# Attention tail of the main loop: double-buffered probs-times-values result in PSUM, and a later slot for the residual and statistics steps

A Trainium2 kernel in raw Bass, reviewed for correctness before it was run.

## The reference

~~~python
import numpy as np
import jax
import jax.numpy as jnp
def _softmax(x, axis=-1):
    return jax.nn.softmax(x, axis=axis)
def _gelu(x):
    return jax.nn.gelu(x, approximate=True)
def _silu(x):
    return jax.nn.silu(x)
def _sigmoid(x):
    return jax.nn.sigmoid(x)
def _layernorm(x, axis=-1, eps=1e-05):
    m = jnp.mean(x, axis=axis, keepdims=True)
    v = jnp.var(x, axis=axis, keepdims=True)
    return (x - m) / jnp.sqrt(v + eps)
def _scatter_add(tgt, idx, src, axis=0):
    return tgt.at[idx].add(src)
def _segment_sum(src, seg, n):
    return jax.ops.segment_sum(src, seg, n)
kernel_name = 'mk_seq_postln_d1_jaxref_r8_2afdf5'
def setup_inputs(seed: int=0):
    np.random.seed(seed)
    _w = jnp.asarray
    def _L0_attn_setup():
        import jax, jax.numpy as jnp
        import numpy as np
        WINDOW = 4
        TOPK = 8
        key = jax.random.key(seed)
        ks = jax.random.split(key, 14)
        B, N, D = (4, 256, 128)
        s = 0.02
        w = lambda k_, shp: jax.random.normal(k_, shp, jnp.float32) * s
        return {'mu': jax.random.normal(ks[0], (B, N, D), jnp.float32), 'Wq': w(ks[1], (D, D)), 'bq': jnp.zeros((D,), jnp.float32), 'Wk': w(ks[2], (D, D)), 'bk': jnp.zeros((D,), jnp.float32), 'Wv': w(ks[3], (D, D)), 'bv': jnp.zeros((D,), jnp.float32), 'Wm1': w(ks[4], (2 * D, D)), 'bm1': jnp.zeros((D,), jnp.float32), 'Wm2': w(ks[5], (D, D)), 'bm2': jnp.zeros((D,), jnp.float32), 'Wo': w(ks[6], (2 * D, D)), 'bo': jnp.zeros((D,), jnp.float32)}
    _L0_attn_in = _L0_attn_setup()
    def _L0_ffn_setup():
        import jax, jax.numpy as jnp
        import numpy as np
        DIM = 128
        HIDDEN = 256
        N_EXPERTS = 8
        TOP_K = 2
        EPS = 1e-06
        def rms_norm(x, scale, eps=EPS):
            ms = jnp.mean(jnp.square(x.astype(jnp.float32)), axis=-1, keepdims=True)
            s = scale.astype(jnp.float32) * jax.lax.rsqrt(ms + eps)
            return x * s.astype(x.dtype)
        def moe_linear(xf, ids, W):
            E = W.shape[0]
            out = jnp.zeros((xf.shape[0], W.shape[1]), dtype=xf.dtype)
            for e in range(E):
                out = out + jnp.where((ids == e)[:, None], xf @ W[e].T, 0.0)
            return out
        key = jax.random.key(seed)
        k1, k2, k3, k4 = jax.random.split(key, 4)
        x = jax.random.normal(k1, (4, 512, DIM), dtype=jnp.float32)
        norm_scale = jnp.ones((DIM,), dtype=jnp.float32)
        w_router = jax.random.normal(k2, (N_EXPERTS, DIM), dtype=jnp.float32) / np.sqrt(DIM)
        lim_up = np.sqrt(6.0 / (DIM + 2 * HIDDEN))
        w_up = jax.random.uniform(k3, (N_EXPERTS, 2 * HIDDEN, DIM), dtype=jnp.float32, minval=-lim_up, maxval=lim_up)
        lim_dn = np.sqrt(6.0 / (HIDDEN + DIM))
        w_down = jax.random.uniform(k4, (N_EXPERTS, DIM, HIDDEN), dtype=jnp.float32, minval=-lim_dn, maxval=lim_dn)
        return {'x': x, 'norm_scale': norm_scale, 'w_router': w_router, 'w_up': w_up, 'w_down': w_down}
    _L0_ffn_in = _L0_ffn_setup()
    _d = {'L0_attn_mu': _L0_attn_in['mu'], 'L0_attn_Wq': _L0_attn_in['Wq'], 'L0_attn_bq': _L0_attn_in['bq'], 'L0_attn_Wk': _L0_attn_in['Wk'], 'L0_attn_bk': _L0_attn_in['bk'], 'L0_attn_Wv': _L0_attn_in['Wv'], 'L0_attn_bv': _L0_attn_in['bv'], 'L0_attn_Wm1': _L0_attn_in['Wm1'], 'L0_attn_bm1': _L0_attn_in['bm1'], 'L0_attn_Wm2': _L0_attn_in['Wm2'], 'L0_attn_bm2': _L0_attn_in['bm2'], 'L0_attn_Wo': _L0_attn_in['Wo'], 'L0_attn_bo': _L0_attn_in['bo'], 'L0_ffn_norm_scale': _L0_ffn_in['norm_scale'], 'L0_ffn_w_router': _L0_ffn_in['w_router'], 'L0_ffn_w_up': _L0_ffn_in['w_up'], 'L0_ffn_w_down': _L0_ffn_in['w_down']}
    _x0 = _d['L0_attn_mu']
    _d['L0_attn_mu'] = jax.random.normal(jax.random.fold_in(jax.random.key(seed), 1), (4, 1024, 128), dtype=_x0.dtype)
    del _x0
    return _d
def reference(L0_attn_mu, L0_attn_Wq, L0_attn_bq, L0_attn_Wk, L0_attn_bk, L0_attn_Wv, L0_attn_bv, L0_attn_Wm1, L0_attn_bm1, L0_attn_Wm2, L0_attn_bm2, L0_attn_Wo, L0_attn_bo, L0_ffn_norm_scale, L0_ffn_w_router, L0_ffn_w_up, L0_ffn_w_down):
    def _L0_attn_ref(mu, Wq, bq, Wk, bk, Wv, bv, Wm1, bm1, Wm2, bm2, Wo, bo):
        import jax, jax.numpy as jnp
        import numpy as np
        WINDOW = 4
        TOPK = 8
        B, N, D = mu.shape
        padded = jnp.pad(mu, ((0, 0), (WINDOW, 0), (0, 0)))
        neighbors = jnp.stack([padded[:, WINDOW - w:WINDOW - w + N, :] for w in range(1, WINDOW + 1)], axis=2)
        self_exp = jnp.broadcast_to(mu[:, :, None, :], neighbors.shape)
        h = jnp.concatenate([self_exp, neighbors], axis=-1)
        h = jax.nn.silu(h @ Wm1 + bm1) @ Wm2 + bm2
        local_msgs = h.mean(axis=2)
        q = mu @ Wq + bq
        k = mu @ Wk + bk
        v = mu @ Wv + bv
        scores = jnp.einsum('bnd,bmd->bnm', q, k) / np.sqrt(D).astype(np.float32)
        causal_mask = jnp.triu(jnp.ones((N, N), dtype=bool), k=1)
        scores = jnp.where(causal_mask[None], -jnp.inf, scores)
        if N > TOPK:
            topk_v, topk_i = jax.lax.top_k(scores, TOPK)
            bi = jnp.arange(B)[:, None, None]
            ni = jnp.arange(N)[None, :, None]
            sparse = jnp.full_like(scores, -jnp.inf).at[bi, ni, topk_i].set(topk_v)
            attn = jax.nn.softmax(sparse, axis=-1)
        else:
            attn = jax.nn.softmax(scores, axis=-1)
        glob = jnp.einsum('bnm,bmd->bnd', attn, v)
        return jnp.concatenate([local_msgs, glob], axis=-1) @ Wo + bo
    def _L0_ffn_ref(x, norm_scale, w_router, w_up, w_down):
        import jax, jax.numpy as jnp
        import numpy as np
        DIM = 128
        HIDDEN = 256
        N_EXPERTS = 8
        TOP_K = 2
        EPS = 1e-06
        def rms_norm(x, scale, eps=EPS):
            ms = jnp.mean(jnp.square(x.astype(jnp.float32)), axis=-1, keepdims=True)
            s = scale.astype(jnp.float32) * jax.lax.rsqrt(ms + eps)
            return x * s.astype(x.dtype)
        def moe_linear(xf, ids, W):
            E = W.shape[0]
            out = jnp.zeros((xf.shape[0], W.shape[1]), dtype=xf.dtype)
            for e in range(E):
                out = out + jnp.where((ids == e)[:, None], xf @ W[e].T, 0.0)
            return out
        B, S, D = x.shape
        skip = x
        xn = rms_norm(x, norm_scale)
        scores = (xn @ w_router.T).astype(jnp.float32)
        scores_topk, idx = jax.lax.top_k(scores, TOP_K)
        weights = jax.nn.softmax(scores_topk, axis=-1)
        xf = jnp.broadcast_to(xn[..., None, :], (B, S, TOP_K, D)).reshape(-1, D)
        ids = idx.reshape(-1)
        up = moe_linear(xf, ids, w_up)
        u, gate = jnp.split(up, 2, axis=-1)
        h = u * jax.nn.silu(gate)
        down = moe_linear(h, ids, w_down)
        down = down.reshape(B, S, TOP_K, D)
        out = jnp.sum(down * weights[..., None].astype(down.dtype), axis=-2)
        return out + skip
    x = L0_attn_mu
    x = _layernorm(x + _L0_attn_ref(x, L0_attn_Wq, L0_attn_bq, L0_attn_Wk, L0_attn_bk, L0_attn_Wv, L0_attn_bv, L0_attn_Wm1, L0_attn_bm1, L0_attn_Wm2, L0_attn_bm2, L0_attn_Wo, L0_attn_bo), axis=-1)
    x = _layernorm(x + _L0_ffn_ref(x, L0_ffn_norm_scale, L0_ffn_w_router, L0_ffn_w_up, L0_ffn_w_down), axis=-1)
    return x
_drawn_inputs = setup_inputs
def setup_inputs(seed=0):
    import zlib
    import numpy as np
    out = dict(_drawn_inputs(seed))
    spreads = {'L0_attn_bq': (0.0, 1.269),
     'L0_attn_bk': (0.0, 2.0),
     'L0_attn_bv': (0.0, 0.356),
     'L0_attn_bm1': (0.0, 0.8),
     'L0_attn_bm2': (0.0, 0.367),
     'L0_attn_bo': (0.0, 0.1),
     'L0_ffn_norm_scale': (1.0, 0.2)}
    factors = {'L0_attn_Wm1': 7.197, 'L0_attn_Wm2': 6.308, 'L0_attn_Wq': 3.725, 'L0_attn_Wv': 2.674}
    for name, (base, spread) in spreads.items():
        noise = np.random.default_rng([zlib.crc32(name.encode()), seed]).standard_normal(out[name].shape)
        drawn = base * np.exp(spread * noise) if base else spread * noise
        out[name] = jnp.asarray(drawn.astype(out[name].dtype))
    for name, factor in factors.items():
        out[name] = (out[name] * factor).astype(out[name].dtype)
    return out
~~~

## The kernel before

This version passed the check below.

Parts that the change does not touch are left out, as marked.

~~~python
import numpy as np
import concourse.bass as bass
from concourse import mybir
from contextlib import ExitStack
P = 128
B, N, D = 4, 1024, 128
T = B * N
TILES = T // P
BT = N // P
WINDOW = 4
TOPK = 8
EXPERTS, HIDDEN = 8, 256
CH = 512
CHUNKS = T // CH
CT = CH // P
G = 4
NG = TILES // G
LN_EPS, RMS_EPS = 1e-5, 1e-6
SCALE = float(1.0 / np.sqrt(D))
MASKED = -1e30
TAKEN = -3e38
CAP = T + P
ROW = D + 3
PAIRS = 2 * T
FTILES = PAIRS // P + EXPERTS - 1
RING = 16
OCTET = 8
DIGITS = 6
AHEAD = 2
WORDS = -(-(RING + AHEAD) // DIGITS)
EARLY = 6
FIRST = 2 * RING
assert FIRST <= EARLY * G * 2 - EXPERTS + 1
WHOLE = FTILES // RING * RING
TURNS = -(-FTILES // RING)
LOOKED = (TURNS - 1) * RING + WORDS * DIGITS
TABLE = (TURNS + 1) * RING
SLOTS = 4
NOWHERE = 1 << 20
ORDER = ([(0, i) for i in range(BT)]
         + [(s, i) for k in range(BT) for s, i in ((1, BT - 1 - k), (2, k))]
         + [(3, i) for k in range(BT // 2) for i in (BT - 1 - k, k)])
def build(nc, io):
    F32, BF16 = mybir.dt.float32, mybir.dt.bfloat16
    I32, U32 = mybir.dt.int32, mybir.dt.uint32
    ALU = mybir.AluOpType
    ACT = mybir.ActivationFunctionType
    X = mybir.AxisListType.X
    ctx = ExitStack()
    with ctx:
        def sb(name, shape, dt=F32):
            return ctx.enter_context(nc.sbuf_tensor(name, shape, dt))
        def sem(name):
            return ctx.enter_context(nc.semaphore(name))
        buckets = nc.dram_tensor("buckets", [EXPERTS * CAP, ROW], F32, kind="Internal").ap()
        ydram = nc.dram_tensor("expert_out", [PAIRS, D], F32, kind="Internal").ap()
        wq = sb("wq", [P, D]); wk = sb("wk", [P, D])
        wm1 = sb("wm1", [P, 2, D])
        wo = sb("wo", [P, 2, D])
        wvT = sb("wvT", [P, D]); wm2T = sb("wm2T", [P, D])
        cols = sb("cols", [P, 4])
        reps = sb("reps", [P, 3, P])
        ident = sb("ident", [P, P])
        cbf = sb("cbf", [P, 4, P], BF16)
        ebase = sb("ebase", [P, G * EXPERTS], BF16)
        iota8 = sb("iota8", [P, EXPERTS])
        dsts = sb("dsts", [P, TILES, 2], I32)
        tiota = sb("tiota", [1, TABLE])
        pow8 = sb("pow8", [1, DIGITS])
        epsc = sb("epsc", [P, 2])
        wvo = sb("wvo", [P, D]); w2o = sb("w2o", [P, D]); bias_bc = sb("bias_bc", [P, D])
        wr = sb("wr", [P, EXPERTS])
        wup = sb("wup", [P, EXPERTS * 2 * HIDDEN])
        wdn = sb("wdn", [P, EXPERTS * HIDDEN])
        xres = sb("xres", [P, TILES, D])
        qT = sb("qT", [P, T]); kT = sb("kT", [P, T]); vp = sb("vp", [P, TILES * D])
        xTc = sb("xTc", [P, 2, CH])
        cb = sb("cb", [P, WINDOW + N])
        pre = sb("pre", [P, WINDOW, CH]); sil = sb("sil", [P, WINDOW, CH])
        sum2 = sb("sum2", [P, 2, CH]); locT = sb("locT", [P, 2, CH])
        ex = sb("ex", [P, 3, N])
        pr = sb("pr", [P, 3, N])
        top = sb("top", [P, 2, 8]); nbias = sb("nbias", [P, 2]); e8 = sb("e8", [P, 2, 8])
        lsum = sb("lsum", [P, 2]); rl = sb("rl", [P, 2])
        pT = sb("pT", [P, 2, CH])
        stats = sb("stats", [P, 2, 6])
        mv = sb("mv", [P, SLOTS, G, 2]); vv = sb("vv", [P, G, 2]); lnv = sb("lnv", [P, G, 2])
        r0 = sb("r0", [P, G, 2]); rsq = sb("rsq", [P, G, 2]); rh = sb("rh", [P, G, 2])
        rstd = sb("rstd", [P, G, 2]); rrs = sb("rrs", [P, G])
        rstd2 = sb("rstd2", [P, SLOTS, G]); nmr = sb("nmr", [P, SLOTS, G])
        xnT = sb("xnT", [P, G * P])
        rows = sb("rows", [P, SLOTS, G, 2, ROW])
        sc = sb("sc", [P, G, EXPERTS])
        r8 = sb("r8", [P, G, 8]); ri = sb("ri", [P, G, 8], U32)
        idxf = sb("idxf", [P, G, 2]); oh = sb("oh", [P, 2, G, EXPERTS])
        chosen = sb("chosen", [P, G, EXPERTS], BF16)
        count = sb("count", [P, EXPERTS]); countb = sb("countb", [P, EXPERTS], BF16)
        cred = sb("cred", [P, EXPERTS])
        sdif = sb("sdif", [P, G]); edif = sb("edif", [P, G]); eden = sb("eden", [P, G])
        rk = sb("rk", [P, G * EXPERTS]); rko = sb("rko", [P, 2, G, EXPERTS])
        posf = sb("posf", [P, 2, G]); posi = sb("posi", [P, SLOTS, 2, G], I32)
        total = sb("total", [P, EXPERTS]); ntf = sb("ntf", [1, EXPERTS])
        totali = sb("totali", [1, EXPERTS], I32); nti = sb("nti", [1, EXPERTS], I32)
        zero8 = sb("zero8", [1, EXPERTS]); sums = sb("sums", [1, EXPERTS]); taken = sb("taken", [1, EXPERTS])
        left = sb("left", [1, EXPERTS]); start0 = sb("start0", [1, 1]); ends = sb("ends", [1, EXPERTS])
        past = sb("past", [1, TABLE, EXPERTS]); step8 = sb("step8", [1, EXPERTS])
        pstep = sb("pstep", [1, TABLE, EXPERTS])
        tef = sb("tef", [1, TABLE]); rowf = sb("rowf", [1, TABLE]); rowg = sb("rowg", [1, TABLE])
        rowlim = sb("rowlim", [1, 1])
        tew = sb("tew", [1, TURNS, WORDS, DIGITS]); packf = sb("packf", [1, TURNS, WORDS])
        pack = sb("pack", [1, TURNS, WORDS], I32)
        rowi = sb("rowi", [1, TABLE], I32)
        pad = sb("pad", [P, ROW])
        xg = sb("xg", [P, RING, ROW]); xgT = sb("xgT", [P, 2, P])
# ... lines 115 to 121 left out
        PS = ctx.enter_context(nc.psum_tensor("PS", [P, 8, 512], F32))
# ... lines 123 to 136 left out
        S_pvg = sem("probs_T_used")
        S_rl = sem("recip_sum_made"); S_y = sem("y_made"); S_st = sem("stats_made"); S_mv = sem("mean_var_made")
        S_ln = sem("ln_var_made"); S_rs = sem("rstd_made"); S_xn = sem("xn_made")
        S_xnt = sem("xn_transposed"); S_xns = sem("xn_T_stored"); S_rt = sem("router_made"); S_rts = sem("router_stored")
# ... lines 141 to 152 left out
        S_ys = [sem(f"y_scattered{i}") for i in range(RING)]
        S_ya = [sem(f"y_fetched{i}") for i in range(NG)]
        S_f1 = sem("choices_added"); S_f3 = sem("final_stats"); S_f4 = sem("final_mean_var")
        S_vv = sem("variance_biased"); S_n1 = sem("rstd_squared"); S_n2 = sem("rstd_error_made"); S_n3 = sem("rstd_refined")
# ... lines 157 to 159 left out
        WLOADS, CLOADS = 9, 8
        def group(u, back, slack=0):
            for late, groups in ((slack, range(NG - TIGHT)), (0, range(NG - TIGHT, NG - 1)), (-1, range(NG - 1, NG))):
                g, r = divmod(u - back - late, G)
                if r == 0 and g in groups:
                    return g
            return None
        def tile_of(u):
            return ORDER[u][0] * BT + ORDER[u][1]
        def settled(engine):
            engine.sem_inc(S_passed, 1)
        W = [(i + 1) * P for _, i in ORDER]
        LAX = 1
        TIGHT = 2
        TOTAL_STEP = EARLY * G + 8
        STEPS = TILES + 7
        QUADS = [-(-w // CH) for w in W]
        QUADS_BEFORE = [sum(QUADS[:u]) for u in range(TILES + 1)]
        ALLSCAT = NG // SLOTS * G * 2 * 16
        @block.sync
        def _(sp):
# ... lines 181 to 225 left out
            y1 = ydram[T:2 * T, :].rearrange("(g t p) n -> g p t n", t=G, p=P)
            for g in range(NG):
                sp.dma_start(ya[:, g * CH:(g + 1) * CH].rearrange("p (t n) -> p t n", n=D), y0[g]).then_inc(S_ya[g], 16)
                sp.dma_start(yb[:, g * CH:(g + 1) * CH].rearrange("p (t n) -> p t n", n=D), y1[g]).then_inc(S_ya[g], 16)
            out = io["out"].rearrange("(g t p) n -> g p t n", t=G, p=P)
            for g in range(NG):
                sp.wait_ge(S_f7, g + 1)
                sp.dma_start(out[g], yb[:, g * CH:(g + 1) * CH].rearrange("p (t n) -> p t n", n=D)).then_inc(S_out, 16)
            sp.wait_ge(S_out, 16 * NG)
        @block.tensor
        def _(pe):
            mm = nc.tensor.matmul
            pe.wait_ge(S_w, 16 * WLOADS)
            mm(PS[:, 6, 0:D], wvT[:], wo[:, 1, :], start=True, stop=True)
            mm(PS[:, 6, D:2 * D], wm2T[:], wo[:, 0, :], start=True, stop=True)
            mm(PS[:, 6, 2 * D:3 * D], reps[:, 0, :], wo[:, 0, :], start=True, stop=False)
            mm(PS[:, 6, 2 * D:3 * D], reps[:, 1, :], wo[:, 1, :], start=False, stop=False)
            mm(PS[:, 6, 2 * D:3 * D], ident[:], reps[:, 2, :], start=False, stop=True).then_inc(S_fold, 1)
            def project(c, h, b):
                pe.wait_ge(S_xT[h], b * 16 + 16)
                for bank, w, made, stored in ((3, wm1[:, 1, :], S_cc, S_cs), (2, wm1[:, 0, :], S_a, S_pre),
                                              (0, wq[:], S_q, S_qs), (1, wk[:], S_k, S_ks)):
                    if not (isinstance(c, int) and c == 0):
                        pe.wait_ge(stored, c)
                    mm(PS[:, bank, :], w, xTc[:, h, :], start=True, stop=True).then_inc(made, 1)
                if isinstance(c, int) and c == 0:
                    pe.wait_ge(S_foldc, 3)
                else:
                    pe.wait_ge(S_vs, c)
                for j in range(CT):
                    last = mm(PS[:, 4, j * D:(j + 1) * D], xTc[:, h, j * P:(j + 1) * P], wvo[:], start=True, stop=True)
                last.then_inc(S_v, 1)
            def local(c, h):
                pe.wait_ge(S_loc, c + 1)
                pe.wait_ge(S_base, c + 1)
                for j in range(CT):
                    last = mm(PS[:, 7, j * D:(j + 1) * D], locT[:, h, j * P:(j + 1) * P], w2o[:], start=True, stop=True)
                last.then_inc(S_l, 1)
            project(0, 0, 0)
            project(1, 1, 0)
            with pe.Fori(0, B - 1) as b:
                project(b * 2 + 2, 0, b + 1)
                local(b * 2, 0)
                project(b * 2 + 3, 1, b + 1)
                local(b * 2 + 1, 1)
            pe.wait_ge(S_c, 16 * CLOADS)
            for s in (S_qs, S_ks, S_pre, S_cs, S_vs):
                pe.wait_ge(s, CHUNKS)
            def scores(u):
                (seq, i), w = ORDER[u], W[u]
                if u >= 2:
                    pe.wait_ge(S_ex, u - 1)
                for c0 in range(0, w, CH):
                    n = min(CH, w - c0)
                    mm(score(u % 2, w)[:, c0:c0 + n], qT[:, seq * N + i * P:seq * N + i * P + P],
                       kT[:, seq * N + c0:seq * N + c0 + n], start=True, stop=c0 + n < w)
                mm(score(u % 2, w)[:, i * P:w], cbf[:, 0, :], cbf[:, 1, :], start=False, stop=True).then_inc(S_sc, 1)
            def attend(u):
                (seq, i), slot = ORDER[u], u % 3
                pe.wait_ge(S_pr, u + 1)
                for g in range(QUADS[u]):
                    q = QUADS_BEFORE[u] + g
                    if q >= 2:
                        pe.wait_ge(S_ts, q - 1)
                    for m in range(g * CT, min((g + 1) * CT, i + 1)):
                        last = nc.tensor.transpose(PS[:, 4 + q % 2, (m - g * CT) * P:(m - g * CT + 1) * P],
                                                   pr[:, slot, m * P:(m + 1) * P], ident[:])
                    last.then_inc(S_tp, 1)
                for g in range(QUADS[u]):
                    q = QUADS_BEFORE[u] + g
                    pe.wait_ge(S_ts, q + 1)
                    if g == 0 and u >= 1:
                        pe.wait_ge(S_y, u)
                    for m in range(g * CT, min((g + 1) * CT, i + 1)):
                        last = mm(PS[:, 6, 0:D], pT[:, q % 2, (m - g * CT) * P:(m - g * CT + 1) * P],
                                  vp[:, seq * N + m * D:seq * N + (m + 1) * D], start=m == 0, stop=m == i)
                    last.then_inc(S_pv, 1)
            def turn_xn(g):
                pe.wait_ge(S_xn, (g + 1) * G)
                if g == 0:
                    pe.wait_ge(S_base, CHUNKS + 1)
                else:
                    pe.wait_ge(S_rks, g)
                for t in range(G):
                    last = nc.tensor.transpose(PS[:, 7, t * P:(t + 1) * P], rows[:, g % SLOTS, t, 0, 0:D], ident[:])
                last.then_inc(S_xnt, 1)
            def route(g):
                if g == 0:
                    pe.wait_ge(S_wrs, 1)
                pe.wait_ge(S_xns, g + 1)
                for t in range(G):
                    last = mm(PS[:, 7, t * EXPERTS:(t + 1) * EXPERTS], xnT[:, t * P:(t + 1) * P], wr[:], start=True, stop=True)
                last.then_inc(S_rt, 1)
            def rank(g):
                pe.wait_ge(S_rts, g + 1)
                pe.wait_ge(S_ch, g + 1)
                if g == EARLY:
                    pe.wait_ge(S_tots, 1)
                if g >= 1:
                    pe.wait_ge(S_cb, g + 1)
                r = PS[:, 7, 0:G * EXPERTS]
                mm(r, cbf[:, 2, :], chosen[:].rearrange("p t e -> p (t e)"), start=True, stop=False)
                mm(r, cbf[:, 0, :], ebase[:], start=False, stop=False)
                for j in range(G - 1):
                    k = G - 1 - j
                    mm(r[:, (j + 1) * EXPERTS:], cbf[:, 3, :], chosen[:, j:j + 1, :].broadcast_to([P, k, EXPERTS]),
                       start=False, stop=False, skip_group_check=True)
                mm(r, cbf[:, 3, :], countb[:].unsqueeze(1).broadcast_to([P, G, EXPERTS]),
                   start=False, stop=True).then_inc(S_rk, 1)
            def totals(part):
                groups = (EARLY, NG)[part]
                pe.wait_ge(S_cb, groups + 1)
                if part == 0:
                    pe.wait_ge(S_rts, groups + 1)
                else:
                    pe.wait_ge(S_rks, groups)
                mm(PS[:, 7, 0:EXPERTS], cbf[:, 3, :], countb[:], start=True, stop=True).then_inc(S_tot, 1)
            pe.wait_ge(S_cb, 1)
            scores(0)
            scores(1)
            local(CHUNKS - 2, 0)
            for u in range(STEPS):
                if u == 1:
                    local(CHUNKS - 1, 1)
                if u + 2 < TILES:
                    scores(u + 2)
                if (g := group(u, 8)) is not None:
                    route(g)
                if u < TILES:
                    attend(u)
                if (g := group(u, 7)) is not None:
                    turn_xn(g)
                if u == TOTAL_STEP:
                    totals(0)
                if (g := group(u, 9, LAX)) is not None:
                    rank(g)
            totals(1)
# ... lines 363 to 366 left out
            def turn_rows(j, r, turn):
                pe.wait_ge(S_g[r % RING], turn * 16 + 16 * (r // RING) + 16)
                if not (isinstance(j, int) and j == 0):
                    pe.wait_ge(S_gs, j)
                nc.tensor.transpose(PS[:, 0, 0:P], xg[:, r % RING, 0:D], ident[:]).then_inc(S_gt, 1)
# ... lines 372 to 377 left out
            def gate(j, r, e):
                pe.wait_ge(S_gs, j + 1)
                if not (isinstance(j, int) and j == 0):
                    pe.wait_ge(S_si, j)
                mm(PS[:, 1, 0:HIDDEN], xgT[:, r % 2, :], wup[:, bass.ds(e * (2 * HIDDEN) + HIDDEN, HIDDEN)],
                   start=True, stop=True).then_inc(S_up, 1)
            def up(j, r, e):
                if not (isinstance(j, int) and j == 0):
                    pe.wait_ge(S_h, j)
                mm(PS[:, 2, 0:HIDDEN], xgT[:, r % 2, :], wup[:, bass.ds(e * (2 * HIDDEN), HIDDEN)],
                   start=True, stop=True).then_inc(S_uu, 1)
            def turn_h(j, r):
# ... lines 390 to 392 left out
                for k in range(2):
                    last = nc.tensor.transpose(PS[:, 3, k * P:(k + 1) * P], hh[:, r % 2, k * P:(k + 1) * P], ident[:])
                last.then_inc(S_ht, 1)
            def down(j, r, e):
                pe.wait_ge(S_hs, j + 1)
                pe.wait_ge(S_yo, j + 1)
                for k in range(2):
                    last = mm(PS[:, 4, 0:D], hT[:, r % 2, k * P:(k + 1) * P],
                              wdn[:, bass.ds(e * HIDDEN + k * D, D)], start=k == 0, stop=k == 1)
                last.then_inc(S_dn, 1)
            first = experts(0)
            turn_rows(0, 0, 0)
# ... lines 405 to 432 left out
        def _(act):
# ... lines 434 to 467 left out
            def exps(u):
# ... lines 469 to 473 left out
                if u >= 2:
                    act.wait_ge(S_rl, u - 1)
                ac(e8[:, slot, :], top[:, slot, :], ACT.Exp, bias=nbias[:, slot:slot + 1], scale=SCALE,
                   accum_out=lsum[:, slot:slot + 1]).then_inc(S_ls, 1)
            def store_probs(u):
                for g in range(QUADS[u]):
# ... lines 480 to 482 left out
                    if q >= 2:
                        act.wait_ge(S_pv, q - 1)
                    ac(pT[:, q % 2, 0:n], PS[:, 4 + q % 2, 0:n], ACT.Copy).then_inc(S_ts, 1)
            def first_rstd(g):
                act.wait_ge(S_vv, g + 1)
# ... lines 488 to 577 left out
            def final_norm(g):
                act.wait_ge(S_m4, g + 1)
                for t in range(G):
                    at = slice((g * G + t) * D, (g * G + t + 1) * D)
                    last = ac(yb[:, at], ya[:, at], ACT.Identity, bias=nm2[:, g % 2, t:t + 1], scale=rs2[:, g % 2, t:t + 1])
                last.then_inc(S_f7, 1)
            for g in range(NG):
                act.wait_ge(S_l2, g + 1)
                ac(ln2[:, g % 2, :], vv2[:, g % 2, :], ACT.Ln).then_inc(S_f5, 1)
                act.wait_ge(S_f5, g + 1)
                ac(r02[:, g % 2, :], ln2[:, g % 2, :], ACT.Exp, scale=-0.5).then_inc(S_f6, 1)
                if g >= 1:
                    final_norm(g - 1)
            final_norm(NG - 1)
        @block.vector
        def _(dve):
            ve = nc.vector
            ts, tt, stt = ve.tensor_scalar, ve.tensor_tensor, ve.scalar_tensor_tensor
            ve.memset(count[:], 0.0)
            ve.memset(zero8[:], 0.0)
# ... lines 598 to 604 left out
            def preact(c, h):
                dve.wait_ge(S_a, c + 1)
                dve.wait_ge(S_cs, c + 1)
                if not (isinstance(c, int) and c == 0):
                    dve.wait_ge(S_sil, c)
                a = PS[:, 2, :].unsqueeze(1).broadcast_to([P, WINDOW, CH])
# ... lines 611 to 614 left out
            def basis(c, b, h):
                dve.wait_ge(S_l, c + 1)
                v = xres[:, bass.ds(b * BT + h * CT, CT), :].rearrange("p t n -> p (t n)")
                tt(v, PS[:, 7, :], v, ALU.add).then_inc(S_base, 1)
            def store_v(c, b, h):
                dve.wait_ge(S_v, c + 1)
                tt(vp[:, bass.ds(b * N + h * CH, CH)].rearrange("p (t n) -> p t n", n=D), PS[:, 4, :].rearrange("p (t n) -> p t n", n=D),
                   bias_bc[:].unsqueeze(1).broadcast_to([P, CT, D]), ALU.add).then_inc(S_vs, 1)
            preact(0, 0)
            dve.wait_ge(S_foldc, 3)
            store_v(0, 0, 0)
            preact(1, 1)
            store_v(1, 0, 1)
            dve.wait_ge(S_x, 16)
            with dve.Fori(0, B - 1) as b:
                preact(b * 2 + 2, 0)
                store_v(b * 2 + 2, b + 1, 0)
                basis(b * 2, b, 0)
                preact(b * 2 + 3, 1)
                store_v(b * 2 + 3, b + 1, 1)
                basis(b * 2 + 1, b, 1)
            dve.wait_ge(S_c, 16 * CLOADS)
            def top8(u):
                s = u % 2
                dve.wait_ge(S_sc, u + 1)
                if u >= 2:
                    dve.wait_ge(S_ls, u - 1)
                ve.max(top[:, s, :], score(s, W[u])).then_inc(S_top, 1)
            def take8(u):
                s = u % 2
                dve.wait_ge(S_top, u + 1)
                if u >= 3:
                    dve.wait_ge(S_tp, QUADS_BEFORE[u - 2])
                ve.match_replace(pr[:, u % 3, 0:W[u]], top[:, s, :], score(s, W[u]), TAKEN).then_inc(S_mt, 1)
                ts(nbias[:, s:s + 1], top[:, s, 0:1], -SCALE, None, ALU.mult).then_inc(S_nb, 1)
            def probs(u):
                w, s = W[u], u % 3
                dve.wait_ge(S_mt, u + 1)
                dve.wait_ge(S_ex, u + 1)
                stt(pr[:, s, 0:w], pr[:, s, 0:w], TAKEN / 2, ex[:, s, 0:w], ALU.is_lt, ALU.mult).then_inc(S_pr, 1)
            def recip_sum(u):
                dve.wait_ge(S_ls, u + 1)
                ve.reciprocal(rl[:, u % 2:u % 2 + 1], lsum[:, u % 2:u % 2 + 1]).then_inc(S_rl, 1)
            def residual(u):
                dve.wait_ge(S_rl, u + 1)
                dve.wait_ge(S_pv, QUADS_BEFORE[u + 1])
                stt(xres[:, tile_of(u), :], PS[:, 6, 0:D], rl[:, u % 2:u % 2 + 1], xres[:, tile_of(u), :],
                    ALU.mult, ALU.add).then_inc(S_y, 1)
            def tile_stats(u):
                dve.wait_ge(S_y, u + 1)
                ve.bn_stats(stats[:, u % 2, :], xres[:, tile_of(u), :]).then_inc(S_st, 1)
            def mean_var(u):
                dve.wait_ge(S_st, u + 1)
                if u >= SLOTS * G:
                    dve.wait_ge(S_nm, u // G - SLOTS + 1)
                ve.bn_aggr(mv[:, u // G % SLOTS, u % G, :], stats[:, u % 2, :]).then_inc(S_mv, 1)
            def variances(g):
                dve.wait_ge(S_mv, (g + 1) * G)
                ts(vv[:, :, 0], mv[:, g % SLOTS, :, 1], LN_EPS, None, ALU.add)
                ts(vv[:, :, 1], mv[:, g % SLOTS, :, 1], 1.0 + RMS_EPS, RMS_EPS * LN_EPS, ALU.mult, ALU.add).then_inc(S_vv, 1)
            def newton1(g):
                dve.wait_ge(S_rs, g + 1)
                tt(rsq[:], r0[:], r0[:], ALU.mult).then_inc(S_n1, 1)
            def newton2(g):
                dve.wait_ge(S_n1, g + 1)
                stt(rh[:], rsq[:], -0.5, vv[:], ALU.mult, ALU.mult).then_inc(S_n2, 1)
            def newton3(g):
                dve.wait_ge(S_n2, g + 1)
                if g >= 1:
                    dve.wait_ge(S_sk, g)
                stt(rstd[:], rh[:], 1.5, r0[:], ALU.add, ALU.mult).then_inc(S_n3, 1)
            def scale_and_shift(g):
                dve.wait_ge(S_n3, g + 1)
                if g >= SLOTS:
                    dve.wait_ge(S_xn, (g - SLOTS + 1) * G)
                ve.tensor_copy(rstd2[:, g % SLOTS], rstd[:, :, 1])
                stt(nmr[:, g % SLOTS], mv[:, g % SLOTS, :, 0], -1.0, rstd[:, :, 1], ALU.mult, ALU.mult).then_inc(S_nm, 1)
                ve.reciprocal(rrs[:], rstd[:, :, 1]).then_inc(S_rr, 1)
            def skip_share(g):
                dve.wait_ge(S_rr, g + 1)
                if g >= SLOTS:
                    dve.wait_ge(S_scat[g % SLOTS], g // SLOTS * (G * 2 * 16))
                stt(rows[:, g % SLOTS, :, 0, D + 2], rstd[:, :, 0], 2.0, rrs[:], ALU.mult, ALU.mult).then_inc(S_sk, 1)
            def rank_experts(g):
                dve.wait_ge(S_rts, g + 1)
                for t in range(G):
                    last = ve.max(r8[:, t, :], sc[:, t, :])
                last.then_inc(S_r8, 1)
            def name_experts(g):
                dve.wait_ge(S_r8, g + 1)
                tt(sdif[:], r8[:, :, 1], r8[:, :, 0], ALU.subtract).then_inc(S_sd, 1)
                for t in range(G):
                    last = ve.max_index(ri[:, t, :], r8[:, t, :], sc[:, t, :])
                last.then_inc(S_ri, 1)
            def float_names(g):
                dve.wait_ge(S_ri, g + 1)
                ve.tensor_copy(idxf[:], ri[:, :, 0:2]).then_inc(S_id, 1)
            def onehots(g):
                dve.wait_ge(S_id, g + 1)
                for k in range(2):
                    last = tt(oh[:, k], iota8[:].unsqueeze(1).broadcast_to([P, G, EXPERTS]),
                              idxf[:, :, k:k + 1].broadcast_to([P, G, EXPERTS]), ALU.is_equal)
                last.then_inc(S_oh, 1)
            def choices(g):
                dve.wait_ge(S_oh, g + 1)
# ... lines 720 to 723 left out
            def weight0(g):
                dve.wait_ge(S_en, g + 1)
                ve.reciprocal(rows[:, g % SLOTS, :, 0, D + 1], eden[:]).then_inc(S_w0, 1)
            def weight1(g):
                dve.wait_ge(S_w0, g + 1)
# ... lines 729 to 753 left out
            def tiles_of(lo, hi):
# ... lines 755 to 759 left out
                step(ve.tensor_reduce(rowf[:, lo:hi], pstep[:, 0:n, 0:EXPERTS - 1], X, ALU.add))
                step(stt(rowg[:, lo:hi], tiota[:, 0:n], float(P), rowf[:, lo:hi], ALU.mult, ALU.add))
            def words(lo, hi):
                for w in range(WORDS):
                    first = lo * RING + w * DIGITS
                    of_turns = tef[:, first:first + (hi - lo) * RING].rearrange("p (t r) -> p t r", r=RING)
                    last = tt(tew[:, lo:hi, w], of_turns[:, :, 0:DIGITS],
                              pow8[:].unsqueeze(1).broadcast_to([1, hi - lo, DIGITS]), ALU.mult)
                step(last)
                step(ve.tensor_reduce(packf[:, lo:hi], tew[:, lo:hi], X, ALU.add))
            def table_first():
# ... lines 771 to 785 left out
                    dve.wait_ge(S_tots, 2)
                    dve.wait_ge(S_taba, 1)
                    ve.tensor_copy(totali[:], total[0:1, :])
                    ts(rowlim[:], total[0:1, EXPERTS - 1:EXPERTS], float((EXPERTS - 1) * CAP), None, ALU.add)
                    ts(start0[:], taken[:, 0:1], float(P), None, ALU.mult)
                    step(ts(ntf[:], total[0:1, :], float(P - 1), None, ALU.add))
                    step(ve.tensor_copy(nti[:], ntf[:]))
                elif part == 1:
                    step(ts(nti[:], nti[:], 7, None, ALU.arith_shift_right))
                    step(ve.tensor_copy(ntf[:], nti[:]))
                    step(tt(left[:], ntf[:], taken[:], ALU.subtract))
                elif part == 2:
                    step(ve.tensor_tensor_scan(ends[:], left[:], zero8[:], 0.0, ALU.add, ALU.add))
                    step(tt(sums[:, 0:EXPERTS - 1], taken[:, 1:EXPERTS], taken[:, 0:EXPERTS - 1], ALU.subtract))
                    step(tt(sums[:, 0:EXPERTS - 1], sums[:, 0:EXPERTS - 1], left[:, 0:EXPERTS - 1], ALU.subtract))
                elif part == 3:
                    step(ts(step8[:, 0:EXPERTS - 1], sums[:, 0:EXPERTS - 1], float(P), float(CAP), ALU.mult, ALU.add))
                elif part == 4:
                    tiles_of(FIRST, LOOKED)
                elif part == 5:
                    ts(rowi[:, FIRST:LOOKED], rowg[:, FIRST:LOOKED], start0[:], rowlim[:], ALU.add, ALU.min)
                    words(1, TURNS)
                elif part == 6:
                    ve.tensor_copy(pack[:, 1:], packf[:, 1:]).then_inc(S_tabd, 1)
            top8(0)
            take8(0)
            for u in range(STEPS):
                if u + 1 < TILES:
                    top8(u + 1)
                if 2 <= u < TILES + 1:
                    tile_stats(u - 2)
                if u < TILES:
                    recip_sum(u)
                if (g := group(u, 6)) is not None:
                    newton1(g)
                if (g := group(u, 7)) is not None:
                    skip_share(g)
                if (g := group(u, 9, LAX)) is not None:
                    name_experts(g)
                if (g := group(u, 11, LAX)) is not None:
                    int_position(g)
                if u + 1 < TILES:
                    take8(u + 1)
                if (g := group(u, 9, LAX)) is not None:
                    float_names(g)
                if 2 <= u < TILES + 1:
                    mean_var(u - 2)
                if (g := group(u, 6)) is not None:
                    newton2(g)
                if (g := group(u, 9, LAX)) is not None:
                    onehots(g)
                if (g := group(u, 10, LAX)) is not None:
                    weight0(g)
                    count_group(g)
                if u < TILES:
                    probs(u)
                if u < 2:
                    basis(CHUNKS - 2 + u, B - 1, u)
                if (g := group(u, 5)) is not None and g < NG - 1:
                    variances(g)
                if (g := group(u, 6)) is not None:
                    newton3(g)
                if (g := group(u, 9, LAX)) is not None:
                    choices(g)
                if (g := group(u, 10, LAX)) is not None:
                    choose_rank(g)
                    weight1(g)
                    add_count(g)
                if 1 <= u < TILES + 1:
                    residual(u - 1)
                if u == TILES:
                    tile_stats(u - 1)
                    mean_var(u - 1)
                    variances(NG - 1)
                if (g := group(u, 6)) is not None:
                    scale_and_shift(g)
                if (g := group(u, 8, LAX)) is not None:
                    rank_experts(g)
                if (g := group(u, 9, LAX)) is not None:
                    weight_den(g)
                if (g := group(u, 10, LAX)) is not None:
                    position(g)
                    round_count(g)
                if u == TOTAL_STEP + 1:
                    table_first()
            def hidden(j, r):
                dve.wait_ge(S_si, j + 1)
                dve.wait_ge(S_uu, j + 1)
                tt(hh[:, r % 2, :], PS[:, 2, 0:HIDDEN], sg[:, r % 2, :], ALU.mult).then_inc(S_h, 1)
            def skips(j, r, turn):
                dve.wait_ge(S_g[r % RING], turn * 16 + 16 * (r // RING) + 16)
                if not (isinstance(j, int) and j < 2):
                    dve.wait_ge(S_yo, j)
                ts(skip[:, r % 2, :], xg[:, r % RING, 0:D], xg[:, r % RING, D + 2:ROW], None, ALU.mult).then_inc(S_ss, 1)
            def weighted(j, r, turn):
                dve.wait_ge(S_dn, j + 1)
                dve.wait_ge(S_ss, j + 1)
                dve.wait_ge(S_g[r], turn * 16 + 16)
                stt(yo[:, r, :], PS[:, 4, 0:D], xg[:, r, D + 1:D + 2], skip[:, r % 2, :], ALU.mult, ALU.add).then_inc(S_yo, 1)
            dve.sem_inc(S_yo, 1)
            skips(0, 0, 0)
# ... lines 887 to 902 left out
            def final_stats(g):
                dve.wait_ge(S_f1, g + 1)
                for t in range(G):
                    last = ve.bn_stats(st2[:, g % 2, t, :], ya[:, (g * G + t) * D:(g * G + t + 1) * D])
                last.then_inc(S_f3, 1)
            def final_mean(g):
                dve.wait_ge(S_f3, g + 1)
                for t in range(G):
                    last = ve.bn_aggr(mv2[:, g % 2, t, :], st2[:, g % 2, t, :])
                last.then_inc(S_f4, 1)
            def final_var(g):
                dve.wait_ge(S_f4, g + 1)
# ... lines 915 to 918 left out
            def final_newton2(g):
                dve.wait_ge(S_m1, g + 1)
                stt(rh2[:, g % 2, :], rq2[:, g % 2, :], -0.5, vv2[:, g % 2, :], ALU.mult, ALU.mult).then_inc(S_m2, 1)
            def final_newton3(g):
                dve.wait_ge(S_m2, g + 1)
                stt(rs2[:, g % 2, :], rh2[:, g % 2, :], 1.5, r02[:, g % 2, :], ALU.add, ALU.mult).then_inc(S_m3, 1)
            def final_shift(g):
                dve.wait_ge(S_m3, g + 1)
                stt(nm2[:, g % 2, :], mv2[:, g % 2, :, 0], -1.0, rs2[:, g % 2, :], ALU.mult, ALU.mult).then_inc(S_m4, 1)
            for g in range(NG + 1):
                if g < NG:
                    final_stats(g)
                if g >= 1:
                    final_newton1(g - 1)
                if g < NG:
                    final_mean(g)
                if g >= 1:
                    final_newton2(g - 1)
                if g < NG:
                    final_var(g)
                if g >= 1:
# ... lines 940 to 942 left out
        def _(pool):
            gp = nc.gpsimd
            pool.wait_ge(S_xT[1], 16)
            gp.dma_start(xres[:], io["mu"].rearrange("(t p) n -> p t n", p=P)).then_inc(S_x, 16)
            def sum_window(c, h, projected=None):
                pool.wait_ge(S_sil, c + 1)
# ... lines 949 to 997 left out
def kernel(**inputs):
# ... lines 999 to 1018 left out
    arrays["ebase"] = np.broadcast_to(np.tile(np.arange(EXPERTS) * CAP, G), (P, G * EXPERTS)).astype(ml_dtypes.bfloat16)
# ... lines 1020 to 1025 left out
    io = {k: nc.dram_tensor(f"in_{k}", a.shape, mybir.dt.from_np(a.dtype), kind="ExternalInput").ap() for k, a in arrays.items()}
    io["out"] = nc.dram_tensor("out", [T, D], mybir.dt.float32, kind="ExternalOutput").ap()
# ... lines 1028 to 1031 left out
~~~

## The change

The change takes the residual add off the critical path between one tile's probs-times-values matmuls and the next. The accumulator in PSUM bank 6 becomes two column slots picked by `u % 2`, so TensorE waits only for the residual two tiles back. VectorE runs `residual(u - 2)`, `tile_stats` and `mean_var` spread over one step. The reciprocal row sums get four slots because they now live longer.

~~~diff
--- before.py
+++ after.py
@@ -80,9 +80,9 @@
         sum2 = sb("sum2", [P, 2, CH]); locT = sb("locT", [P, 2, CH])
         ex = sb("ex", [P, 3, N])
         pr = sb("pr", [P, 3, N])
         top = sb("top", [P, 2, 8]); nbias = sb("nbias", [P, 2]); e8 = sb("e8", [P, 2, 8])
-        lsum = sb("lsum", [P, 2]); rl = sb("rl", [P, 2])
+        lsum = sb("lsum", [P, 2]); rl = sb("rl", [P, 4])
         pT = sb("pT", [P, 2, CH])
         stats = sb("stats", [P, 2, 6])
         mv = sb("mv", [P, SLOTS, G, 2]); vv = sb("vv", [P, G, 2]); lnv = sb("lnv", [P, G, 2])
         r0 = sb("r0", [P, G, 2]); rsq = sb("rsq", [P, G, 2]); rh = sb("rh", [P, G, 2])
@@ -293,12 +293,12 @@
                     last.then_inc(S_tp, 1)
                 for g in range(QUADS[u]):
                     q = QUADS_BEFORE[u] + g
                     pe.wait_ge(S_ts, q + 1)
-                    if g == 0 and u >= 1:
-                        pe.wait_ge(S_y, u)
+                    if g == 0 and u >= 2:
+                        pe.wait_ge(S_y, u - 1)
                     for m in range(g * CT, min((g + 1) * CT, i + 1)):
-                        last = mm(PS[:, 6, 0:D], pT[:, q % 2, (m - g * CT) * P:(m - g * CT + 1) * P],
+                        last = mm(PS[:, 6, u % 2 * D:(u % 2 + 1) * D], pT[:, q % 2, (m - g * CT) * P:(m - g * CT + 1) * P],
                                   vp[:, seq * N + m * D:seq * N + (m + 1) * D], start=m == 0, stop=m == i)
                     last.then_inc(S_pv, 1)
             def turn_xn(g):
                 pe.wait_ge(S_xn, (g + 1) * G)
@@ -653,13 +653,15 @@
                 dve.wait_ge(S_ex, u + 1)
                 stt(pr[:, s, 0:w], pr[:, s, 0:w], TAKEN / 2, ex[:, s, 0:w], ALU.is_lt, ALU.mult).then_inc(S_pr, 1)
             def recip_sum(u):
                 dve.wait_ge(S_ls, u + 1)
-                ve.reciprocal(rl[:, u % 2:u % 2 + 1], lsum[:, u % 2:u % 2 + 1]).then_inc(S_rl, 1)
+                if u >= 4:
+                    dve.wait_ge(S_y, u - 3)
+                ve.reciprocal(rl[:, u % 4:u % 4 + 1], lsum[:, u % 2:u % 2 + 1]).then_inc(S_rl, 1)
             def residual(u):
                 dve.wait_ge(S_rl, u + 1)
                 dve.wait_ge(S_pv, QUADS_BEFORE[u + 1])
-                stt(xres[:, tile_of(u), :], PS[:, 6, 0:D], rl[:, u % 2:u % 2 + 1], xres[:, tile_of(u), :],
+                stt(xres[:, tile_of(u), :], PS[:, 6, u % 2 * D:(u % 2 + 1) * D], rl[:, u % 4:u % 4 + 1], xres[:, tile_of(u), :],
                     ALU.mult, ALU.add).then_inc(S_y, 1)
             def tile_stats(u):
                 dve.wait_ge(S_y, u + 1)
                 ve.bn_stats(stats[:, u % 2, :], xres[:, tile_of(u), :]).then_inc(S_st, 1)
@@ -812,9 +814,9 @@
             for u in range(STEPS):
                 if u + 1 < TILES:
                     top8(u + 1)
                 if 2 <= u < TILES + 1:
-                    tile_stats(u - 2)
+                    residual(u - 2)
                 if u < TILES:
                     recip_sum(u)
                 if (g := group(u, 6)) is not None:
                     newton1(g)
@@ -828,9 +830,9 @@
                     take8(u + 1)
                 if (g := group(u, 9, LAX)) is not None:
                     float_names(g)
                 if 2 <= u < TILES + 1:
-                    mean_var(u - 2)
+                    tile_stats(u - 2)
                 if (g := group(u, 6)) is not None:
                     newton2(g)
                 if (g := group(u, 9, LAX)) is not None:
                     onehots(g)
@@ -840,21 +842,22 @@
                 if u < TILES:
                     probs(u)
                 if u < 2:
                     basis(CHUNKS - 2 + u, B - 1, u)
-                if (g := group(u, 5)) is not None and g < NG - 1:
-                    variances(g)
+                if 2 <= u < TILES + 1:
+                    mean_var(u - 2)
                 if (g := group(u, 6)) is not None:
                     newton3(g)
                 if (g := group(u, 9, LAX)) is not None:
                     choices(g)
                 if (g := group(u, 10, LAX)) is not None:
                     choose_rank(g)
                     weight1(g)
                     add_count(g)
-                if 1 <= u < TILES + 1:
+                if (g := group(u, 5)) is not None and g < NG - 1:
+                    variances(g)
+                if u == TILES:
                     residual(u - 1)
-                if u == TILES:
                     tile_stats(u - 1)
                     mean_var(u - 1)
                     variances(NG - 1)
                 if (g := group(u, 6)) is not None:
~~~

## The check

The check is the build for the chip, then a run in the instruction-level simulator with its race detector on. The run must end, and the outputs must be finite and agree with the reference within bounds. The ways it can end:

A. it passes
B. a data race: two accesses to the same memory (SBUF, PSUM or DRAM) that nothing orders, a PSUM bank conflict among them
C. a semaphore race: a wait that different increments can meet, or an increment or clear that is not ordered with a wait and can change what the wait sees
D. deadlock or hang: instructions wait on each other for ever, whether the build finds the cycle, the simulator stops, or the run times out
E. NaN or inf turns up in an output or on the way
F. wrong values: finite, but they differ from the reference by more than the check allows
G. a read of memory that was never written or still holds another tile's data, or an access out of bounds
H. the build refuses the kernel: no space, an operand or instruction that the hardware rules do not allow, or a check of the builder such as low-precision accumulation
I. the chip stops the program with an error

## The review, before the run

**Bank 6, the place that deserves the least trust.** TensorE writes `PS[:, 6, u % 2 * D:(u % 2 + 1) * D]` in `attend(u)`. VectorE reads the same expression in `residual(u)`. The slots are columns 0–127 and 128–255, both inside one 2 KiB bank and on all 128 partitions.

Before the change, `pe.wait_ge(S_y, u)` made PV(u) wait for residual(u-1), so the two engines were never in bank 6 together. Now PV(u) waits for `S_y >= u - 1`, which is residual(u-2) only. That protects the bytes of the reused slot but not the bank.

The first case is u = 1, where PV(1) has no `S_y` wait at all.
- PV(1) needs `S_pr >= 2` (probs(1), VectorE step 1) and `S_ts >= 2`.
- residual(0) is now in VectorE step 2, after `top8(3)`. It needs `S_rl >= 1` and `S_pv >= 1`, both met by tile 0.
- `top8(3)` waits for scores(3), which TensorE issues before attend(1), so this gives no edge from PV(1).
- No path leads from residual(0) to PV(1) either, since probs(1) comes earlier on VectorE.

The pair is unordered. The same holds for PV(u) against residual(u-1) up to u = 30, and at u = 31 against residual(30) in step 32. Overlap in time is also likely: after probs(u), TensorE does transposes, waits for ScalarE copies and then runs PV(u), while VectorE finishes its step, does one `max` and runs residual(u-1).

The Trainium skill's PSUM page says that a TensorE write and a VectorE read in one bank and quadrant collide even at disjoint columns, and asks for guarding by bank and quadrant. The visible remainder of the kernel keeps that rule: transposes alternate between banks 4 and 5, and router and rank work in bank 7 is chained through `S_xns`, `S_rts` and `S_rks`.

**Written-bits.** `start=m == 0` for tile u clears the bits of the whole bank, but tile u-1's group has already stopped in TensorE order. Data stays and no group is cut. The fold at the start already puts several groups in bank 6 this way.

**Slot reuse by bytes.** PV(u) overwrites what residual(u-2) read, and `S_y >= u - 1` covers exactly that. Safe.

**`rl`.** `recip_sum(u)` writes slot `u % 4`, last read by residual(u-4), and waits `S_y >= u - 3`. residual(u-2) is already issued in that step, so the wait is met. The column is read after `S_rl >= u + 1`. `lsum` keeps two slots and its `S_rl` wait on ScalarE. Safe.

**Counts.** residual runs for 0..30 in steps 2..32, and residual(31) follows under `u == TILES`. That gives 32 increments of `S_y`, in order, and likewise for `S_st` and `S_mv`. `variances(g)` stays in step 4g+5, now after `mean_var(4g+3)` of the same step, and still waits `S_mv >= 4(g+1)`. Group 7 stays in the tail.

**`stats` and `mv`.** `tile_stats(u)` waits for residual(u), which follows `mean_var(u-2)` on VectorE, so `stats[u % 2]` is free. `mv` reuse keeps its `S_nm` wait.

**Deadlock.** residual moves later past `top8` and the end of the former step, none of which needs it. PV(u) needs residual(u-2) from the start of VectorE step u, before probs(u), which TensorE already needs. residual(u-2) needs PV(u-2), two TensorE steps back. No cycle.

**Numerics, shapes, space.** The arithmetic is unchanged, each slot is 128 fp32 columns, and `rl` grows by 8 bytes per partition. No new uninitialised read: each slot is written by a start matmul before `S_pv`.

The open point is whether the detector judges PSUM by bank or by byte. By byte everything is ordered; by bank the bank-6 pair is a conflict.

A 0.14, B 0.80, C 0.01, D 0.01, E 0.005, F 0.01, G 0.01, H 0.01, I 0.005

Forecast: B

## The result

The version failed with a data race.

~~~text
PsumBankConflict: PSUM bank conflict (core 0): PE WRITE(PS) and the earlier DVE READ(PS) both use PSUM bank 6, partitions 0-31, and nothing orders them: the earlier instruction is DVE instruction #46 and engine PE is only synchronized with DVE instructions through #43. Two engines may not access one 2048-byte PSUM bank within the same 32-partition quadrant at the same time, reads included and whether or not their bytes overlap (here partitions 0-127 on DVE and 0-127 on PE): the bank is one single-ported RAM per partition and the hardware does not arbitrate. On trn2 the NEFF runs to completion and NRT reports TRAINIUM_NC_ERROR_TYPE_PSUM_COLLISION (NRT_EXEC_COMPLETED_WITH_ERR, code 1004), a colliding read can return corrupted data and a colliding Activation or DVE write is mostly dropped; measured for every pairing of a PE write, an Activation read or write and a DVE read or write in one block, clean across quadrants and across banks. Order the two with a semaphore wait, or put them on different banks. (neuron-cc's scheduler fences such pairs, in a pass concourse does not run; Tile serializes the accesses to each PSUM bank.)
Prior Instruction I-4809 : DVE TensorScalarPtr wait:S[attention_out_made]>=1 out=[dt.float32@xres_set:[[4096, 128], [1, 128]]] in=[dt.float32@PS_set+3072:[[4096, 128], [1, 128]], dt.float32@rl_set:[[4, 128], [1, 1]], dt.float32@xres_set:[[4096, 128], [1, 128]]] op0=AluOpType.mult reverse0=False op1=AluOpType.add reverse1=False apply_transpose=False is_tensor_scalar_addr=False is_scalar_tensor_tensor=True is_tensor_tensor_scan=False negate_second_output=False  update:S[y_made]++1
Current Instruction I-1248 :  PE Matmult wait:S[probs_T_stored]>=2 out=[dt.float32@PS_set+3200:[[4096, 128], [1, 128]]] in=[dt.float32@vp_set:[[4096, 128], [1, 128]], dt.float32@pT_set+512:[[1024, 128], [1, 128]]] start_tensor_calc=True stop_tensor_calc=False tile_size=(128, 128) tile_position=(0, 0) 
~~~

## The repair

A later version passed the same check. Against the failing version:

~~~diff
--- before.py
+++ after.py
@@ -288,22 +288,22 @@
                     if q >= 2:
                         pe.wait_ge(S_ts, q - 1)
                     for m in range(g * CT, min((g + 1) * CT, i + 1)):
                         last = nc.tensor.transpose(PS[:, 4 + q % 2, (m - g * CT) * P:(m - g * CT + 1) * P],
                                                    pr[:, slot, m * P:(m + 1) * P], ident[:])
                     last.then_inc(S_tp, 1)
                 for g in range(QUADS[u]):
                     q = QUADS_BEFORE[u] + g
                     pe.wait_ge(S_ts, q + 1)
-                    if g == 0 and u >= 2:
-                        pe.wait_ge(S_y, u - 1)
+                    if g == 0 and u >= 1:
+                        pe.wait_ge(S_y, u)
                     for m in range(g * CT, min((g + 1) * CT, i + 1)):
-                        last = mm(PS[:, 6, u % 2 * D:(u % 2 + 1) * D], pT[:, q % 2, (m - g * CT) * P:(m - g * CT + 1) * P],
+                        last = mm(PS[:, 6, 0:D], pT[:, q % 2, (m - g * CT) * P:(m - g * CT + 1) * P],
                                   vp[:, seq * N + m * D:seq * N + (m + 1) * D], start=m == 0, stop=m == i)
                     last.then_inc(S_pv, 1)
             def turn_xn(g):
                 pe.wait_ge(S_xn, (g + 1) * G)
                 if g == 0:
                     pe.wait_ge(S_base, CHUNKS + 1)
                 else:
                     pe.wait_ge(S_rks, g)
                 for t in range(G):
@@ -654,19 +654,19 @@
                 stt(pr[:, s, 0:w], pr[:, s, 0:w], TAKEN / 2, ex[:, s, 0:w], ALU.is_lt, ALU.mult).then_inc(S_pr, 1)
             def recip_sum(u):
                 dve.wait_ge(S_ls, u + 1)
                 if u >= 4:
                     dve.wait_ge(S_y, u - 3)
                 ve.reciprocal(rl[:, u % 4:u % 4 + 1], lsum[:, u % 2:u % 2 + 1]).then_inc(S_rl, 1)
             def residual(u):
                 dve.wait_ge(S_rl, u + 1)
                 dve.wait_ge(S_pv, QUADS_BEFORE[u + 1])
-                stt(xres[:, tile_of(u), :], PS[:, 6, u % 2 * D:(u % 2 + 1) * D], rl[:, u % 4:u % 4 + 1], xres[:, tile_of(u), :],
+                stt(xres[:, tile_of(u), :], PS[:, 6, 0:D], rl[:, u % 4:u % 4 + 1], xres[:, tile_of(u), :],
                     ALU.mult, ALU.add).then_inc(S_y, 1)
             def tile_stats(u):
                 dve.wait_ge(S_y, u + 1)
                 ve.bn_stats(stats[:, u % 2, :], xres[:, tile_of(u), :]).then_inc(S_st, 1)
             def mean_var(u):
                 dve.wait_ge(S_st, u + 1)
                 if u >= SLOTS * G:
                     dve.wait_ge(S_nm, u // G - SLOTS + 1)
                 ve.bn_aggr(mv[:, u // G % SLOTS, u % G, :], stats[:, u % 2, :]).then_inc(S_mv, 1)
~~~

## Which parts matter

Each of these was run through the same check:

- only the part of the repair at lines 297 to 300 (from `if g == 0 and u >= 2:`) of the failing version: gave wrong values ("output 0 (4, 1024, 128): relative error 1.017e-01 (under 2e-2 is asked for); farthest at (0, 414, 89): 1.7270737886428833 for 2.463437795639038")
- only the part of the repair at lines 663 to 663 (from `stt(xres[:, tile_of(u), :], PS[:, 6, u % 2 * D:(u % 2 + 1) * D], rl[:,`) of the failing version: failed with a data race, as before

## Why

**The fault.** The relaxed wait opens the race, and the new slots do not close it. The matmul writes `PS[:, 6, u % 2 * D:(u % 2 + 1) * D]`, and its guard was relaxed to `if g == 0 and u >= 2: pe.wait_ge(S_y, u - 1)`. The two slots are columns 0–127 and 128–255, so they are disjoint in bytes but lie in one 2 KiB bank. The relaxed wait protects the bytes of the slot being reused. Nothing keeps TensorE out of bank 6 while VectorE reads the other slot.

**The pair in the message.** Bank 6 starts at element 6 · 512 = 3072.
- The VectorE read is at `PS_set+3072`, which is slot 0, with `rl` and `xres` at offset 0. It waits for a count of 1, which is `QUADS_BEFORE[1]`. That is `residual(0)`.
- The matmul writes `PS_set+3200`, which is 3072 + 128, slot 1. It waits `probs_T_stored>=2`, so q = 1, and `pT_set+512` agrees. `QUADS[0]` is 1, so q = 1 is tile 1. `start_tensor_calc=True stop_tensor_calc=False` fits m = 0 with i = 1. That is the first matmul of `attend(1)`.

At u = 1 the relaxed guard gives no `S_y` wait at all. The newest VectorE work that `attend(1)` waits for is `probs(1)`, through `pe.wait_ge(S_pr, u + 1)`. After `probs(1)`, VectorE runs `basis` for the last chunk, then in step 2 `top8(3)`, then `residual(0)`. That is three instructions on, which agrees with the tool's "#46" against "through #43". In the other direction, of the probs-times-values matmuls `residual(0)` waits for tile 0's alone. So the pair has no order either way. The relaxed wait leaves the same gap between tile u's matmuls and `residual(u - 1)` on later trips; the message shows only the first.

**What the repair does.** The part at lines 297 to 300 restores `pe.wait_ge(S_y, u)` from u = 1 on, and writes `PS[:, 6, 0:D]` for every tile. With that part alone the race no longer appears and the run reaches the comparison. Since the message says overlap of bytes does not matter, the wait is what removes the race: the matmul now starts only after `residual(u - 1)` has completed. This is a real cure, because it orders the two engines.

That part alone gives wrong values, because `residual` still reads `u % 2`. For odd u it reads columns 128–255, which the tail no longer writes. The visible code last wrote them in the fold at the start (`mm(PS[:, 6, D:2 * D], wm2T[:], wo[:, 0, :], ...)`). The farthest error is at token 414 of sequence 0, tile 414 // 128 = 3; `ORDER` begins with sequence 0 in order, so u = 3, an odd trip.

The part at line 663 alone leaves the race as before. It is needed only so that reader and writer name the same columns. The repair therefore returns to one accumulator.

**What has nothing to do with it.** The four slots of `rl`, the wait `S_y, u - 3` in `recip_sum`, and the later place of `residual`, `tile_stats`, `mean_var` and `variances` all stay in the passing version.

**Not settled.** No run restores the wait while keeping both slots. By the argument above it would order the pair and keep the columns consistent (not run). Placing the slots in two different banks would keep the intended overlap, but whether a bank is free in this phase is not shown (not run). The timing of the repaired version is not shown.

## On a chip

Yes, if the two instructions overlap in time: the Trainium skill's page on PSUM reports that a TensorE write and a VectorE read in one bank and quadrant raise `PSUM_COLLISION` even at disjoint columns, with the run ending in status 1004 and most colliding reads wrong. Here the damaged read would be the attention result added into `xres`. No run of this kernel on a chip is shown, so how often the two would meet is unknown.

## The review in hindsight

The review was right, and its first worked case is the pair that the tool names: the matmuls of tile 1 against `residual(0)`. The deciding step was the sentence "That protects the bytes of the reused slot but not the bank." From there it followed the edges in both directions. It ruled out `top8(3)` as an ordering edge because scores(3) is issued before attend(1), and it noted that probs(1) comes before `residual(0)` on VectorE.

The checks on `rl`, the `S_y` counts and `variances` also held, since those parts of the change stay in the version that passed. That version waits for more on TensorE (`S_y` at `u`) and still runs to its end, which supports the deadlock check as well. The one thing left open was whether the detector works "by bank or by byte". The message answers that: it judges by bank and 32-partition quadrant, reads included.

## What to carry to other kernels

When a PSUM accumulator is split into two slots, work out the bank of each slot as well as its columns; two column ranges in one 2 KiB bank and the same 32-partition quadrant still need an order, such as a semaphore wait, between a TensorE write and a VectorE or ScalarE read. When a wait is relaxed by one trip, ask what else the old wait kept apart, and take the first trip on which it vanishes altogether. When a slot expression is changed or undone, change writer and reader together: here the part with the restored wait and the changed writer removed the race, but without the changed reader it gave wrong values.
